# A change to a kernel

A Trainium2 kernel in Tile. Each change is traced through the code before it is run; then its result is given, and at the end why.

## The kernel

This version passes the check below. Parts that the changes do not touch are left out, as marked.

~~~python
import math
from contextlib import ExitStack, nullcontext
import concourse.bass as bass
import concourse.tile as tile
from concourse import mybir
from concourse.masks import make_identity
from concourse._compat import with_exitstack
F32 = mybir.dt.float32
BF16 = mybir.dt.bfloat16
I32 = mybir.dt.int32
AF = mybir.ActivationFunctionType
ALU = mybir.AluOpType
AX = mybir.AxisListType
PSUM = bass.MemoryType.PSUM
DRAM = bass.MemoryType.DRAM
P = 128
# ... lines 17 to 21 left out
WC = 512
DI = 512
NG = DI // P
DS = 16
# ... lines 26 to 38 left out
def gnn_kernel(ctx: ExitStack, tc: tile.TileContext, n: int, a: dict, out: bass.AP):
# ... lines 40 to 42 left out
    consts = ctx.enter_context(tc.tile_pool(name="consts", bufs=1))
    keep = ctx.enter_context(tc.tile_pool(name="keep", bufs=1))
    small = ctx.enter_context(tc.tile_pool(name="small", bufs=4))
# ... lines 46 to 53 left out
    def load(pool, name):
        t = pool.tile(list(a[name].shape), F32, name=name)
# ... lines 56 to 62 left out
    def rstd_of(dst, var):
        std = small.tile([P, var.shape[1]], F32, name="std")
        nc.scalar.activation(std, var, AF.Sqrt, bias=eps_t)
# ... lines 66 to 70 left out
    def standardize(dst, y, mean, rstd):
        nc.vector.tensor_scalar(dst, y, mean, rstd, op0=ALU.subtract, op1=ALU.mult)
# ... lines 73 to 78 left out
    def transposed(pool, psum, src, name):
        pt = psum.tile([P, D // P, P], F32, name="ps")
# ... lines 81 to 83 left out
        nc.scalar.copy(t, pt)
        return t
    def aggregate(atp, psum, it, rhs, cols, jh=JH, source=None):
# ... lines 87 to 91 left out
            at = atp.tile([P, jh, P], F32, name="at")
# ... lines 93 to 97 left out
    def attend(pool, psum, w, rhs):
        acc = psum.tile([P, D], F32, name="acc")
        for j0 in range(0, nt, 4):
            m = min(4, nt - j0)
            pt = psum.tile([P, 4, P], F32, name="ps")
# ... lines 103 to 105 left out
            nc.scalar.copy(wt[:, :m, :], pt[:, :m, :])
# ... lines 107 to 111 left out
    def projections(wpool, psum):
# ... lines 113 to 116 left out
        for k in range(2):
            pt = psum.tile([DA, P], F32, name="ps")
            nc.tensor.transpose(pt, w1[:, k, :], ident)
            wt = wpool.tile([DA, P], F32, name=f"w1t{k}")
            nc.scalar.copy(wt, pt)
            pw = psum.tile([P, DA], F32, name="ps")
            nc.tensor.matmul(pw, wt, w2, start=True, stop=True)
            for h in range(2):
                nc.scalar.copy(wkq[h][:, k, (1 - h) * DA:(2 - h) * DA], pw)
    with tc.tile_pool(name="l1b", bufs=1) as wpool, tc.tile_pool(name="l1at", bufs=2) as l1at:
        X0 = F[:, :, :D]
        with tc.tile_pool(name="l0", bufs=1) as pool, tc.tile_pool(name="l0w", bufs=2) as work, \
                tc.tile_pool(name="l0at", bufs=4) as atp, \
                tc.tile_pool(name="l0p", bufs=2, space=PSUM) as psum:
            xa = pool.tile([P, nt, D + 1], F32, name="xa")
            nc.vector.memset(xa[:, :, D:], 1.0)
            for it in range(nt):
                if it:
                    acc = aggregate(atp, psum, it, xa, D + 1)
                else:
                    acc = aggregate(atp, psum, it, xa, D + 1, J0, a["x"])
                    w0 = load(pool, "w0")
                xt = work.tile([P, D // P, P], F32, name="xt")
                nc.sync.dma_start(xt, a["xT"][:, :, it * P:(it + 1) * P])
                deg = small.tile([P, 1], F32, name="deg")
                nc.vector.tensor_scalar_add(deg, acc[:, D:D + 1], 1.0)
                nc.vector.reciprocal(rdeg[:, it:it + 1], deg)
                m = work.tile([P, D], F32, name="m")
                nc.vector.tensor_scalar_mul(m, acc[:, :D], rdeg[:, it:it + 1])
                mt = transposed(work, psum, m, "mt")
                po = psum.tile([P, D], F32, name="po")
                for k in range(4):
                    nc.tensor.matmul(po, xt[:, k, :] if k < 2 else mt[:, k - 2, :], w0[:, k, :],
                                     start=(k == 0), stop=(k == 3))
                y = work.tile([P, D], F32, name="y")
                nc.vector.tensor_add(y, po, xa[:, it, :D])
                layernorm(X0[:, it, :], y)
                if it == nt // 2:
                    projections(pool, psum)
# ... lines 156 to 162 stand in the diff
                return tmp.tile([P, NG, 3 + WC], F32, name="t")
            gw = load(wpool, "gcn_w")
            w_dt = wpool.tile([32 * (NG - 1) + DTR, P + D + P], F32, name="w_dt")
            gb, one = w_dt[0:1, P:P + D], w_dt[0:1, P + D:]
            nc.sync.dma_start(gb, bass.AP(tensor=a["gcn_b"].tensor, offset=a["gcn_b"].offset, ap=[[0, 1], [1, D]]))
            nc.vector.memset(one, 1.0)
            def by_channel(name):
                t = wpool.tile([P, D // P], F32, name=name)
                nc.sync.dma_start(t, bass.AP(tensor=a[name].tensor, offset=a[name].offset, ap=[[1, P], [P, D // P]]))
                return t
            g1, b1 = by_channel("ln1_g"), by_channel("ln1_b")
            w_in, conv_w, conv_b, b_dt, d_skip, w_out, A = (
                load(wpool, x) for x in ("w_in", "conv_w", "conv_b", "b_dt", "D_skip", "w_out", "A_log"))
            nc.scalar.activation(A, A, AF.Exp)
            nc.vector.tensor_scalar_mul(A, A, -1.0)
            carry = wpool.tile([P, DS, NG], F32, name="carry")
            nc.vector.memset(carry, 0.0)
            last = wpool.tile([P, NG, 3], F32, name="last")
            nc.vector.memset(last, 0.0)
            w_sp = wpool.tile([P, NG, 32 * (NG - 1) + DTR], F32, name="w_sp")
            nc.vector.memset(w_sp, 0.0)
            for g in range(NG):
                nc.sync.dma_start(w_dt[32 * g:32 * g + DTR, :P], a["w_dt"][:, g * P:(g + 1) * P])
                nc.sync.dma_start(w_sp[:, :, 32 * g:32 * g + DTR], a["w_xp"][:, :, :DTR])
            for k in range(2):
                nc.sync.dma_start(w_sp[:, :, 32 * k + DTR:32 * k + DTR + DS],
                                  a["w_xp"][:, :, DTR + k * DS:DTR + (k + 1) * DS])
            wg = wpool.tile([P, 2, D + 2], F32, name="wg")
            nc.sync.dma_start(wg[:, :, :D], a["gat_w"])
            for k, v in enumerate(("attn_src", "attn_dst")):
                r = scratch()[:, 0, :D]
                nc.sync.dma_start(r, bass.AP(tensor=a[v].tensor, offset=a[v].offset, ap=[[0, P], [1, D]]))
                for i in range(2):
                    scr = scratch()[:, 0, :D]
                    nc.vector.scalar_tensor_tensor(scr, wg[:, i, :D], 1.0, r, op0=ALU.mult, op1=ALU.mult,
                                                   accum_out=wg[:, i, D + k:D + k + 1])
            mhalf = wpool.tile([P, 4], F32, name="mhalf")
            nc.vector.memset(mhalf, -0.5)
            ends = []
            while not ends or ends[-1] < npad:
                prev = ends[-1] if ends else 0
                ends.append(min(npad, prev + min(WC, (len(ends) + 1) * P)))
# ... lines 205 to 210 stand in the diff
            def convolve():
                rest = []
                full = 0
                for it in range(nt):
                    cb = cpsum.tile([P, 2, D], F32, name="cb")
                    acc, tp = cb[:, 0, :], cb[:, 1, :]
                    for j in range(nt):
                        if j % JC == 0:
                            m = min(JC, nt - j)
                            at = l1at.tile([P, JC, P], F32, name="at")
                            nc.sync.dma_start(at[:, :m, :], a["adjT"][it][:, j:j + m, :])
                        nc.tensor.matmul(acc, at[:, j % JC, :], X0[:, j, :], start=(j == 0), stop=(j == nt - 1))
                        if j % JC == JC - 1:
                            if rest:
                                rest.pop(0)()
                            yield full
                    m = cwork.tile([P, D], F32, name="m")
                    nc.scalar.copy(m, acc)
                    if rest:
                        rest.pop(0)()
                    yield full
                    if rest:
                        rest.pop(0)()
                        full += 1
                    for k in range(2):
                        nc.tensor.transpose(tp[:, k * P:(k + 1) * P], m[:, k * P:(k + 1) * P], ident)
                    mt = cwork.tile([P, D], F32, name="m")
                    nc.scalar.copy(mt, tp)
# ... lines 239 to 241 left out
                    h = cwork.tile([P, D], F32, name="hn")
# ... lines 243 to 250 left out
                    def norm(h=h, rs=rs, nb=nb):
                        tc.keep_in_program_order(nc.scalar.activation(h, h, AF.Identity, scale=rs, bias=nb))
                    def turn(it=it, h=h):
                        c = next(x for x in range(nch) if it * P < ends[x])
                        i = it * P - starts[c]
                        if i == 0:
                            hTs[c] = ch.tile([P, D // P, WC], F32, name="hT")
                        pt = psum.tile([P, WC], F32, name="ps")
                        for k in range(2):
                            nc.tensor.transpose(pt[:, k * P:(k + 1) * P], h[:, k * P:(k + 1) * P], ident)
                        for k in range(2):
                            nc.scalar.activation(hTs[c][:, k, i:i + P], pt[:, k * P:(k + 1) * P], AF.Identity,
                                                 scale=g1[:, k:k + 1], bias=b1[:, k:k + 1])
                    rest = [measure, lambda: None, norm, turn]
                    while it == 0 and rest:
                        rest.pop(0)()
# ... lines 267 to 275 left out
            def pump(steps=1, tiles=0):
                nonlocal done
                while steps > 0 or done < min(tiles, nt):
                    t = next(stream, None)
                    if t is None:
                        return values()
                    done, steps = t, steps - 1
            def values():
# ... lines 284 to 288 left out
                pt = psum.tile([P, WC], F32, name="ps")
                for k in range(2):
                    nc.tensor.transpose(pt[:, k * P:(k + 1) * P], X[:, it, k * P:(k + 1) * P], ident)
                xt = cwork.tile([P, D], F32, name="m")
                nc.scalar.copy(xt, pt[:, :D])
                po = psum.tile([P, WC], F32, name="ps")
                for k in range(2):
                    nc.tensor.matmul(po[:, :D + 2], xt[:, k * P:(k + 1) * P], wg[:, k, :], start=(k == 0), stop=(k == 1))
                nc.scalar.copy(col[:, it, :], po[:, D:D + 2])
                g = F[:, it, D:]
                nc.scalar.activation(g, col[:, it, 0:1], AF.Exp, scale=0.2)
                nc.scalar.mul(F[:, it, :D], po[:, :D], g)
            def project(c, g, w):
                ps = psum.tile([P, WC], F32, name="ps")
                for k in range(2):
                    nc.tensor.matmul(ps[:, :w], w_in[:, k, g * P:(g + 1) * P], hTs[c][:, k, :w],
                                     start=(k == 0), stop=(k == 1))
                return ps[:, :w]
            def head(c):
                w = ends[c] - starts[c]
                xc = scratch()
                nc.gpsimd.tensor_copy(xc[:, :, :3], last)
                u = us[c] = ch.tile([P, NG, WC], F32, name="u", bufs=1)[:, :, :w]
                for g in range(NG + 1):
                    if g < NG:
                        nc.scalar.copy(xc[:, g, 3:3 + w], project(c, g, w))
                        nc.scalar.activation(u[:, g, :], xc[:, g, 0:w], AF.Identity, scale=conv_w[:, g, 0:1],
                                             bias=conv_b[:, g:g + 1])
# ... lines 317 to 329 stand in the diff
                                     start=(g == 0), stop=(g == NG - 1))
                left = scratch()[:w_sp.shape[2], 0, :w]
                nc.scalar.copy(left, ps[:w_sp.shape[2], :w])
                bc = rows_of[c] = l1d.tile([2, DS, w], F32, name=f"bc{c}")
                for k in range(2):
                    nc.sync.dma_start(bc[k], left[32 * k + DTR:32 * k + DTR + DS])
                yield None
                v, e = (scratch()[:, :, :w] for _ in range(2))
                for g0 in range(0, NG, 2):
                    pair = [psum.tile([P, WC], F32, name="ps") for _ in range(2)]
                    with tc.high_priority():
                        for g, ps in enumerate(pair, g0):
                            k = slice(32 * g, 32 * g + DTR)
                            nc.tensor.matmul(ps[:, :w], w_dt[k, :P], left[k], start=True, stop=True)
                    for g, ps in enumerate(pair, g0):
# ... lines 345 to 363 stand in the diff
            def gate_input(c, i):
                m = us[c].shape[2] // P
                if i == 0:
                    szs[c] = ch.tile([P, WC // P, DI], F32, name="sz", bufs=1)[:, :m, :]
                ps = psum.tile([P, DI], F32, name="ps")
                for k in range(2):
# ... lines 370 to 410 stand in the diff
                        nc.tensor.matmul(y[:, g * P:(g + 1) * P], h[:, g, i * P:(i + 1) * P], ident, is_transpose=True,
                                         start=(first and g == 0), stop=(last and g == NG - 1))
            def gate(c, ys):
                for i, y in enumerate(ys):
                    nc.vector.tensor_mul(szs[c][:, i, :], y, szs[c][:, i, :])
            def gated(c, i):
                pt = psum.tile([P, NG, P], F32, name="ps")
                for g in range(NG):
                    nc.tensor.transpose(pt[:, g, :], szs[c][:, i, g * P:(g + 1) * P], ident)
                gt = tmp.tile([P, NG, P], F32, name="gt", bufs=1)
                nc.scalar.copy(gt, pt)
                return gt
            def residual(c, i, gt):
                it = starts[c] // P + i
                po = psum.tile([P, WC], F32, name="ps")[:, :D]
                for g in range(NG):
                    nc.tensor.matmul(po, gt[:, g, :], w_out[:, g, :], start=(g == 0), stop=(g == NG - 1))
                nc.vector.tensor_add(X[:, it, :], X0[:, it, :], po)
            def back(c):
                m = szs[c].shape[1]
                mv = small.tile([P, WC // P, 2], F32, name="mvc")
                ahead = gated(c, 0)
                for i in range(m):
                    gt, ahead = ahead, gated(c, i + 1) if i + 1 < m else None
                    residual(c, i, gt)
                    stats(mv[:, i, :], X[:, starts[c] // P + i, :])
                rs = small.tile([P, WC // P], F32, name="rsc")
                power(rs[:, :m], mv[:, :m, 1])
                nb = small.tile([P, WC // P], F32, name="nbc")
                nc.gpsimd.tensor_tensor(nb[:, :m], mv[:, :m, 0], rs[:, :m], op=ALU.mult)
                nc.gpsimd.tensor_scalar(nb[:, :m], nb[:, :m], -1.0, None, op0=ALU.mult)
                yield
                for i in range(m):
                    it = starts[c] // P + i
                    x = nc.scalar.activation(X[:, it, :], X[:, it, :], AF.Identity, scale=rs[:, i:i + 1], bias=nb[:, i:i + 1])
                    if i == 0:
                        tc.keep_in_program_order(x)
                nonlocal ready
# ... lines 449 to 502 stand in the diff
            for i in range(m):
                it = starts[nch - 1] // P + i
                gt, ahead = ahead, gated(nch - 1, i + 1) if i + 1 < m else None
                residual(nch - 1, i, gt)
                mv = small.tile([P, 2], F32, name="mv")
                stats(mv, X[:, it, :])
                rs, nb = (small.tile([P, 1], F32, name=x) for x in ("rs", "nb"))
                power(rs, mv[:, 1:2])
                nc.gpsimd.tensor_scalar(nb, mv[:, 0:1], rs, -1.0, op0=ALU.mult, op1=ALU.mult)
                nc.scalar.activation(X[:, it, :], X[:, it, :], AF.Identity, scale=rs, bias=nb)
                while valued < ready:
                    values()
                ready = it + 1
            while valued < nt:
                values()
    half = nt // 2 * P
    nseg = npad // SEG
    with tc.tile_pool(name="l3", bufs=1) as pool, tc.tile_pool(name="l3d", bufs=1, space=DRAM) as dram:
        kT = [pool.tile([2 * DA, half], F32, name=f"kT{p}") for p in range(2)]
        qd = [dram.tile([nt, 2 * DA, P], F32, name=f"qd{p}") for p in range(2)]
        mhalf = pool.tile([P, 1], F32, name="mhalf")
        nc.vector.memset(mhalf, -0.5)
        def power(rs, mv):
            nc.gpsimd.tensor_scalar(rs, mv[:, 1:2], EPS, None, op0=ALU.add)
            nc.gpsimd.tensor_tensor(rs, rs, mhalf, op=ALU.pow)
        def key_and_query(work, ps, p, it, xt):
            h, j = divmod(it * P, half)
            for k in range(2):
                nc.tensor.matmul(ps, wkq[h][:, k, :], xt[:, k, :], start=(k == 0), stop=(k == 1))
            key, query = (slice(x * DA, (x + 1) * DA) for x in (h, 1 - h))
            nc.scalar.copy(kT[p][key, j:j + P], ps[key, :])
            q = work.tile([2 * DA, P], F32, name="q")
            nc.scalar.copy(q[query, :], ps[query, :])
            for x in (0, DA):
                nc.sync.dma_start(qd[p][it, x:x + DA, :], q[query, :])
        def layer2_any():
            with tc.tile_pool(name="l2", bufs=1) as pool, tc.tile_pool(name="l2w", bufs=2) as work, \
                    tc.tile_pool(name="l2p", bufs=3, space=PSUM) as psum:
# ... lines 541 to 546 left out
                for it in range(nt):
# ... lines 548 to 551 left out
                    nc.scalar.copy(H[:, it, :], po)
                    for k, v in enumerate((asr, ads)):
# ... lines 554 to 556 left out
                for j0 in range(0, nt, 4):
                    m = min(4, nt - j0)
                    pt = psum.tile([P, 4, P], F32, name="ps")
                    for j in range(m):
                        nc.tensor.transpose(pt[:, j, :], col[:, j0 + j, 0:1].to_broadcast([P, P]), ident)
                    nc.scalar.copy(src[:, j0 * P:(j0 + m) * P], pt[:, :m, :].rearrange("p a b -> p (a b)"))
                for it in range(nt):
# ... lines 564 to 569 left out
                    nc.scalar.activation(sn, src[:, :n], AF.Identity, bias=col[:, it, 1:2])
# ... lines 571 to 575 left out
                    nc.scalar.activation(sn, sn, AF.Exp, bias=neg)
# ... lines 577 to 585 left out
                    nc.scalar.activation(ex, ex, AF.Exp)
                    nc.vector.scalar_tensor_tensor(o, o, 0.0, X[:, it, :], op0=ALU.max, op1=ALU.add)
                    nc.vector.scalar_tensor_tensor(X[:, it, :], ex, -1.0, o, op0=ALU.add, op1=ALU.add)
# ... lines 589 to 594 left out
                    key_and_query(work, psum.tile([P, P], F32, name="ps"), 0, it, xt)
        with tc.tile_pool(name="l2c", bufs=1) as cpool:
            fit = cpool.tile([1, 1], I32, name="fit")
            ats = [cpool.tile([P, min(JH, nt - j0), P], F32, name=f"at{j0}") for j0 in range(0, nt, JH)]
            for k, at in enumerate(ats):
                nc.sync.dma_start(at, a["adjT"][0][:, k * JH:k * JH + at.shape[1], :])
            with tc.tile_pool(name="l2a", bufs=1) as wpool, \
                    tc.tile_pool(name="l2p", bufs=3, space=PSUM) as psum:
# ... lines 603 to 606 left out
                pm = psum.tile([2, P], F32, name="ps")
# ... lines 608 to 612 left out
                ps = psum.tile([1, 1], F32, name="ps")
# ... lines 614 to 618 left out
                nc.scalar.activation(q, col[:, :, 0], AF.Exp, scale=0.8)
                eps = cpool.tile([P, nt], F32, name="eps")
                nc.scalar.activation(eps, col[:, :, 1], AF.Exp, scale=-1.0)
                nc.vector.tensor_scalar_mul(eps, eps, 1e-8)
                r = cpool.tile([P, npad], F32, name="r")
                for j0 in range(0, nt, 4):
                    m = min(4, nt - j0)
                    pt = psum.tile([P, 4, P], F32, name="ps")
                    for j in range(m):
                        nc.tensor.transpose(pt[:, j, :], col[:, j0 + j, 1:2].to_broadcast([P, P]), ident)
                    nc.scalar.activation(r[:, j0 * P:(j0 + m) * P], pt[:, :m, :].rearrange("p a b -> p (a b)"),
                                         AF.Exp, scale=-0.8)
            def layer2():
                with tc.tile_pool(name="l2", bufs=1) as pool, tc.tile_pool(name="l2w", bufs=2) as work, \
                        tc.tile_pool(name="l2at", bufs=4) as atp, \
                        tc.tile_pool(name="l2p", bufs=3, space=PSUM) as psum:
                    def project(it):
                        xt = transposed(work, psum, X[:, it, :], "xt")
                        key_and_query(work, psum.tile([P, P], F32, name="ps"), 0, it, xt)
                    for it in range(nt):
                        acc = psum.tile([P, D + 1], F32, name="acc")
                        for j0 in range(0, nt, JH):
                            m = min(JH, nt - j0)
                            if it:
                                at = atp.tile([P, JH, P], F32, name="at")
# ... lines 644 to 647 left out
                            nc.vector.tensor_tensor(
                                w[:, :m, :], r[:, None, it * P:(it + 1) * P].to_broadcast([P, m, P]),
                                q[:, j0:j0 + m, None].to_broadcast([P, m, P]), op=ALU.max)
# ... lines 651 to 662 left out
                        nc.scalar.activation(ex, ex, AF.Exp)
                        o = work.tile([P, D], F32, name="o")
                        nc.scalar.activation(o, acc[:, :D], AF.Relu, scale=den)
                        nc.vector.scalar_tensor_tensor(o, ex, -1.0, o, op0=ALU.add, op1=ALU.add)
# ... lines 667 to 671 left out
                        nc.gpsimd.tensor_scalar(X[:, it, :], o, mv[:, 0:1], rs, op0=ALU.subtract, op1=ALU.mult)
# ... lines 673 to 681 left out
        for k, x in enumerate((-0.5, -1.0, 0.3, 1.5)):
# ... lines 683 to 689 left out
        if npad > n:
            nc.vector.reduce_sum(valid, ident[:, P - (npad - n):], axis=AX.X)
            nc.vector.tensor_scalar(valid, valid, -1.0, 1.0, op0=ALU.mult, op1=ALU.add)
# ... lines 693 to 697 left out
        here = tc.keep_in_program_order
        def in_order(op):
            return lambda *x, **k: tc.keep_in_program_order(op(*x, **k))
        def scores(work, psum, p, q, e):
            copy = in_order(nc.scalar.copy) if p else nc.scalar.copy
# ... lines 703 to 705 left out
            for c0 in range(0, half, KC):
                pl = psum.tile([P, 2, 512], F32, name="sc", bufs=1)
                ws = [min(KC, n - c0 - h * half) for h in range(2)]
                with tc.high_priority() if not p else nullcontext():
                    for h, w in enumerate(ws):
# ... lines 711 to 716 left out
                if ws[0] == ws[1]:
                    copy(halves[:, :, c0:c0 + ws[0]], pl[:, :, :ws[0]])
                else:
                    for h, w in enumerate(ws):
                        copy(halves[:, h, c0:c0 + w], pl[:, h, :w])
                yield
        def aggregated(atp, psum, it, rhs, each=J3):
# ... lines 724 to 726 left out
                at = atp.tile([P, J3, P], F32, name="at")
# ... lines 728 to 734 left out
        def diffused(work, atp, psum, p, it, out, each=J3):
# ... lines 736 to 738 left out
            if p:
                s = work.tile([P, D], F32, name="s")
                nc.sync.dma_start(s, sd[it])
                nc.gpsimd.tensor_tensor(t, t, s, op=ALU.add)
# ... lines 743 to 746 left out
            nc.vector.scalar_tensor_tensor(d, acc, rd, t, op0=ALU.mult, op1=ALU.add)
            out.append(d)
        def attended(work, psum, e, rhs, tp=2, copy=nc.scalar.copy):
            acc = psum.tile([P, D], F32, name="acc")
            for j0 in range(0, nt, 4):
# ... lines 752 to 756 left out
                copy(wt[:, :m, :], pt[:, :m, :])
# ... lines 758 to 762 left out
        def last_of(steps):
            *_, x = steps
# ... lines 765 to 779 left out
        def crossing(work, v, top, base, lim, add=ALU.add, reached=ALU.is_ge):
            k = top.shape[1]
            cs = work.tile([P, k], F32, name="cs", bufs=1)
            nc.vector.tensor_tensor_scan(cs, ones[:, :k], top, initial=base, op0=ALU.mult, op1=add)
# ... lines 784 to 793 left out
        def search_short(work, sm, e, total, v, kept):
# ... lines 795 to 799 left out
            nc.scalar.activation(e, e, AF.Exp, bias=neg, accum_out=total)
            nc.scalar.activation(top, top, AF.Exp, bias=neg)
# ... lines 802 to 806 left out
        def search_long(work, sm, e, total, v, kept, halves=False):
# ... lines 808 to 814 left out
            here(nc.scalar.activation(junk, e, AF.Exp, bias=neg[:, 0:1], scale=0.5, accum_out=root))
            yield
            here(nc.scalar.activation(e, e, AF.Exp, bias=neg[:, 1:2], accum_out=total))
# ... lines 818 to 827 left out
            here(nc.scalar.activation(junk, e, AF.Relu, bias=nc1, accum_out=f1))
            yield
            here(nc.scalar.activation(junk, e, AF.Sign, bias=c1, scale=-1.0, accum_out=sg))
            yield
            nc.vector.tensor_scalar(k1, sg, -0.5, npad / 2, op0=ALU.mult, op1=ALU.add)
            nc.vector.scalar_tensor_tensor(m1, k1, c1, f1, op0=ALU.mult, op1=ALU.add)
            rc, na = t("rc"), t("na")
            nc.vector.reciprocal(rc, c1)
            nc.vector.tensor_scalar(na, m1, lim, rc, op0=ALU.add, op1=ALU.mult)
            den, nu, p, q = t("den"), t("nu"), t("p"), t("q")
            nc.vector.tensor_scalar(den, k1, 0.5, UNDER, op0=ALU.mult, op1=ALU.add)
            nc.vector.reciprocal(den, den)
            nc.vector.tensor_scalar(nu, na, UNDER, den, op0=ALU.add, op1=ALU.mult)
            nc.vector.tensor_scalar(p, nu, 0.0, 1.0, op0=ALU.max, op1=ALU.add)
# ... lines 842 to 848 left out
            nc.gpsimd.tensor_tensor(big, k1, na, op=ALU.subtract)
            nc.gpsimd.tensor_scalar(big, big, 32.0, HUGE, op0=ALU.is_lt, op1=ALU.mult)
            s, dm, ends, same = t("s"), t("dm"), t1(sm, "ends", 2), t("same")
            nc.gpsimd.tensor_tensor(s, c2, c1, op=ALU.subtract)
            nc.gpsimd.tensor_scalar(same, s, 0.0, None, op0=ALU.is_equal)
            nc.gpsimd.tensor_tensor(s, s, same, op=ALU.add)
            nc.gpsimd.tensor_scalar(ends, factors[:, 2:], k1, 1.0, op0=ALU.mult, op1=ALU.max)
            yield
            here(nc.scalar.activation(junk, e, AF.Relu, bias=nc2, accum_out=f2))
            yield
            here(nc.scalar.activation(junk, e, AF.Sign, bias=c2, scale=-1.0, accum_out=sg))
            yield
            nc.vector.tensor_scalar(k2, sg, -0.5, npad / 2, op0=ALU.mult, op1=ALU.add)
            nc.vector.scalar_tensor_tensor(m2, k2, c2, f2, op0=ALU.mult, op1=ALU.add)
# ... lines 863 to 865 left out
            nc.vector.tensor_scalar(s, s, ends[:, 0:1], ends[:, 1:2], op0=ALU.max, op1=ALU.min)
            nc.vector.reciprocal(s, s)
            c3 = t("c3")
            nc.vector.scalar_tensor_tensor(c3, c2, UNDER, m2, op0=ALU.mult, op1=ALU.add)
            nc.vector.tensor_scalar(c3, c3, lim, s, op0=ALU.add, op1=ALU.mult)
            nc.vector.scalar_tensor_tensor(c3, c3, c2, big, op0=ALU.add, op1=ALU.max)
            rest, base = t("rest"), t("base")
            cand = candidates(work)
            for h, r in enumerate((rest, base)):
# ... lines 875 to 882 left out
            nc.gpsimd.tensor_scalar(base, base, rest, total, op0=ALU.add, op1=ALU.subtract)
# ... lines 884 to 886 left out
            cs = crossing(work, v, top, base, lim, ALU.subtract, ALU.is_le)
# ... lines 888 to 893 left out
            nc.vector.tensor_scalar(upper, upper, v, 0.0, op0=ALU.is_equal, op1=ALU.add, accum_out=r[:, :1])
            nc.vector.tensor_sub(r[:, :1], r[:, 1:], r[:, :1])
            drops = sm.tile([P, 2, 8], F32, name="drop")
            nc.vector.tensor_tensor(drops, count[:, None, :].to_broadcast([P, 2, 8]),
                                    r[:, :, None].to_broadcast([P, 2, 8]), op=ALU.is_ge)
            nc.vector.tensor_scalar(drops, drops, -HUGE, v, op0=ALU.mult, op1=ALU.add)
            sums = t1(sm, "sums", 2)
            for i, c in enumerate((0, half)):
                drop = drops[:, i, :]
                part = e[:, c:c + half]
                with tc.issue_after(bound[0].ins):
# ... lines 905 to 919 left out
        def first(work, psum, it, acc, f, xf):
# ... lines 921 to 924 left out
            for i, v in enumerate((xf, xa)):
# ... lines 926 to 932 left out
            for k in range(4):
                mm = nc.tensor.matmul(ps[:, 0, :], xt[:, k, :], (u1 if k < 2 else u2)[:, 0, k % 2, :],
                                      start=(k == 0), stop=(k == 3))
                if k == 0:
                    tc.keep_in_program_order(mm)
# ... lines 938 to 944 left out
            nc.scalar.copy(Y[:, it, :], ps[:, 1, :])
            nc.scalar.copy(G[:, it, :], pg[:, 0, :])
            key_and_query(work, pg[:, 1, :P], 1, it, xt[:, 2:, :])
            yield
        def second(work, psum, it, acc, f, xf):
            h = work.tile([P, D], F32, name="h")
            nc.vector.scalar_tensor_tensor(h, acc, f, xf, op0=ALU.mult, op1=ALU.add)
            xb = work.tile([P, D], F32, name="t")
            nc.gpsimd.tensor_tensor(xb, X[:, it, :], b3, op=ALU.add)
# ... lines 954 to 958 left out
            nc.gpsimd.tensor_scalar(h, h, mv[:, 0:1], rs, op0=ALU.subtract, op1=ALU.mult)
            nc.gpsimd.tensor_tensor(h, h, g3, op=ALU.mult)
            nc.gpsimd.tensor_tensor(h, h, xb, op=ALU.add)
# ... lines 962 to 969 left out
            here(nc.scalar.activation(h, h, AF.Identity, scale=rs, bias=nb))
# ... lines 971 to 973 left out
        def unresolved(sm, psum, p):
# ... lines 975 to 977 left out
            nc.vector.scalar_tensor_tensor(a, tot, -TOP_P, kept, op0=ALU.mult, op1=ALU.add)
            nc.vector.scalar_tensor_tensor(f1, tot, tol, a, op0=ALU.mult, op1=ALU.add)
            nc.vector.tensor_scalar(f1, f1, 0.0, None, op0=ALU.is_ge)
            nc.vector.tensor_sub(a, a, v)
            nc.vector.scalar_tensor_tensor(f2, tot, -tol, a, op0=ALU.mult, op1=ALU.add)
            nc.vector.scalar_tensor_tensor(f1, f2, 0.0, f1, op0=ALU.is_lt, op1=ALU.mult)
            nc.vector.tensor_scalar(f1, f1, -1.0, 1.0, op0=ALU.mult, op1=ALU.add)
# ... lines 985 to 991 left out
        def both(*parts):
            parts = list(parts)
            while parts:
                parts = [x for x in parts if next(x, parts) is not parts]
        with tc.tile_pool(name="l3w", bufs=2) as work, tc.tile_pool(name="l3s", bufs=4) as sm, \
                tc.tile_pool(name="l3at", bufs=3) as atp:
# ... lines 998 to 1004 left out
            with tc.tile_pool(name="l3p", bufs=2, space=PSUM) as psum:
                es, searches, xfs, todo = {}, {}, [], None
                for i in range(-1, nt):
                    parts = []
                    if i + 1 < nt:
                        parts.append(start(0, i + 1, es, searches, search_short))
                    more = range(len(xfs), min(nt, i + DL + 1))
                    for j in more[:1]:
                        parts.append(diffused(work, atp, psum, 0, j, xfs))
                    both(*parts)
                    if todo is not None:
                        next(todo)
                    if i + 1 < nt:
                        next(searches[i + 1])
                    for j in more[1:]:
                        both(diffused(work, atp, psum, 0, j, xfs))
                    if i >= 0:
                        f = normalizer(sm, kepts[0][:, i:i + 1], tots[0][:, i:i + 1])
                        values = attended(work, psum, es[i], X)
                        next(values)
                        if todo is not None:
                            next(todo)
                        todo = first(work, psum, i, last_of(values), f, xfs[i])
                        next(todo)
                both(todo)
                fl0 = unresolved(sm, psum, 0)
            with tc.tile_pool(name="l3q", bufs=3, space=PSUM) as psum:
                es, searches, xfs = {}, {}, []
                result = iter(())
                for i in range(-2, nt + 1):
                    def search(t):
                        if 0 <= t < nt:
                            next(searches[t])
                    values, logits, spread = iter(()), iter(()), iter(())
                    if 0 < i:
                        values = attended(work, psum, es[i - 1], G, 3, in_order(nc.scalar.copy))
# ... lines 1041 to 1044 left out
                    def slot(products, looks, pair=False):
                        if pair:
                            next(logits, None)
                        for _ in range(products * len(more)):
                            next(spread, None)
                        if pair:
                            next(logits, None)
                        next(values, None)
# ... lines 1053 to 1055 left out
                    next(result, None)
# ... lines 1057 to 1059 left out
                    next(logits, None)
                    next(result, None)
                    for _ in range(3 * len(more)):
                        next(spread, None)
                    next(logits, None)
                    search(i + 2)
                    next(values, None)
                    search(i)
                    next(result, None)
                    slot(3, i + 1, True)
                    slot(3, i + 1, True)
                    for _ in result:
# ... lines 1072 to 1081 left out
                    if 0 < i:
                        f = normalizer(sm, kepts[1][:, i - 1:i], tots[1][:, i - 1:i])
                        result = second(work, psum, i - 1, next(values), f, xfs[i - 1])
# ... lines 1085 to 1091 left out
        def top_p(work, sm, pw, e, total):
# ... lines 1093 to 1098 left out
            for step in (8, 4, 2, 1):
# ... lines 1100 to 1102 left out
                nc.vector.scalar_tensor_tensor(c, d, lo, c, op0=ALU.add, op1=ALU.mult)
# ... lines 1104 to 1106 left out
            for k in range(23):
                over()
                nc.vector.tensor_scalar(d, mass, lim, 0.5 if k < 22 else 1.0, op0=ALU.is_ge, op1=ALU.subtract)
                nc.vector.scalar_tensor_tensor(c, d, bits[:, k:k + 1], c, op0=ALU.mult, op1=ALU.add)
# ... lines 1111 to 1114 left out
            nc.vector.tensor_scalar(ties, ties, d, 1.0, op0=ALU.mult, op1=ALU.add)
            nc.vector.tensor_scalar(junk, e, c, None, op0=ALU.is_equal)
            r = work.tile([P, n], F32, name="rank", bufs=1)
            nc.vector.tensor_tensor_scan(r, junk, junk, initial=0.0, op0=ALU.add, op1=ALU.max)
# ... lines 1119 to 1123 left out
        def again(p, it):
            with tc.tile_pool(name="l3w", bufs=2) as work, tc.tile_pool(name="l3s", bufs=1) as sm, \
                    tc.tile_pool(name="l3at", bufs=2) as atp, tc.tile_pool(name="l3p", bufs=2, space=PSUM) as psum:
# ... lines 1127 to 1135 left out
                nc.vector.tensor_scalar(neg, m8[:, 0:1], -1.0, math.log(1.5), op0=ALU.mult, op1=ALU.add)
                nc.scalar.activation(e, e, AF.Exp, bias=neg, accum_out=total)
# ... lines 1138 to 1141 left out
                both((second if p else first)(work, psum, it, acc, f, xfs[0]))
# ... lines 1143 to 1149 left out
def kernel(**inputs):
# ... lines 1151 to 1154 left out
    n = i["x"].shape[0]
    nt = -(-n // P)
    npad = nt * P
    def rows(w):
        return w.reshape(w.shape[0] // P, P, *w.shape[1:]).swapaxes(0, 1)
    x = np.pad(i["x"], ((0, npad - n), (0, 0)))
    adj = np.pad(i["adj"], ((0, npad - n), (0, npad - n)))
    u = {k: np.stack([rows(m.T) for m in i[f"L3_gnn_{k}"]], 1) for k in ("U1", "U2")}
    arrays = {
        "x": rows(x),
        "xT": rows(x.T),
        "adj": adj[:, :n],
        "adjT": adj.reshape(nt, P, nt, P).transpose(0, 3, 2, 1),
        "w0": rows(i["L0_gnn_W"].T),
        "gcn_w": rows(i["L1_gnn_gcn_w"]),
# ... lines 1170 to 1172 left out
        "w_in": rows(i["L1_gnn_w_in"]),
        "conv_w": rows(i["L1_gnn_conv_w"]),
        "conv_b": rows(i["L1_gnn_conv_b"]),
        "w_xp": rows(i["L1_gnn_w_xp"]),
        "w_dt": i["L1_gnn_w_dt"],
        "b_dt": rows(i["L1_gnn_b_dt"]),
        "A_log": rows(i["L1_gnn_A_log"]),
        "D_skip": rows(i["L1_gnn_D_skip"]),
        "w_out": rows(i["L1_gnn_w_out"]),
        "gat_w": rows(i["L2_gnn_W"].T),
        "attn_src": i["L2_gnn_attn_src"],
        "attn_dst": i["L2_gnn_attn_dst"],
        "W1": rows(i["L3_gnn_W1"].T),
        "W2": i["L3_gnn_W2"].T,
        "W3": rows(i["L3_gnn_W3"].T),
# ... lines 1188 to 1194 left out
    aps = {
        k: nc.dram_tensor(f"in_{k}", v.shape, mybir.dt.from_np(v.dtype), kind="ExternalInput").ap()
# ... lines 1197 to 1203 left out
~~~

## The check

Each version is built for the chip and then run in the instruction-level simulator with its race detector on. The run must end, and the outputs must be finite and agree with the reference within bounds. A version can fail by a data race, a semaphore race, a deadlock, NaN or inf, wrong values, a read of memory that it has not written, or a refusal by the build. The simulator fills memory that was never written with NaN and refuses most reads of bytes that still belong to an earlier tile. Tile gives a tile its slot at its first write; tiles of one tag take their slots in the order in which the code first writes them, while other ready work may be reordered; a deadlock over slots is found when the kernel is built. The race detector takes semaphore waits and drains, with what follows from them, as order. Queue order serves between TensorE's matmuls and transposes, except in the row-tile case below; on another engine it does not order a compute instruction's write after an earlier compute instruction's read, whatever the distance. It also counts as data races, when nothing orders them, two engines on one PSUM bank and 32-partition quadrant, reads included; two matmuls from different row tiles of one tiling mode into one bank and quadrant; and two Pool instructions in which different Q7 cores both read or both write the same 16 partitions, the cores being counted from each operand's start partition. A wait on an engine's compute instruction covers its earlier compute instructions. Most reads of SBUF or PSUM bytes last written under another tensor's name are refused, padding included.

## Change 1, to the kernel above

~~~diff
--- before.py
+++ after.py
@@ -156,7 +156,8 @@
         with tc.tile_pool(name="l1aw", bufs=1) as cwork, tc.tile_pool(name="l1c", bufs=2) as ch, \
                 tc.tile_pool(name="l1t", bufs=3) as tmp, tc.tile_pool(name="l1s", bufs=2) as work, \
                 tc.tile_pool(name="l1y", bufs=1, space=PSUM) as ypsum, \
-                tc.tile_pool(name="l1p", bufs=3, space=PSUM) as psum, \
+                tc.tile_pool(name="l1p", bufs=1, space=PSUM) as psum, \
+                tc.tile_pool(name="l1a", bufs=2, space=PSUM) as apsum, \
                 tc.tile_pool(name="l1d", bufs=1, space=DRAM) as l1d, \
                 tc.tile_pool(name="l1q", bufs=1, space=PSUM) as cpsum:
             def scratch():
@@ -205,6 +206,11 @@
             nch = len(ends)
             starts = [0] + ends[:-1]
             hTs, us, szs, rows_of = {}, {}, {}, {}
+            pin = lambda x: x
+            chain = []
+            def chained(op, *x, **k):
+                with tc.issue_after(chain[-1].ins) if chain else nullcontext():
+                    chain.append(op(*x, **k))
             def power(rs, var):
                 nc.gpsimd.tensor_scalar(rs, var, EPS, None, op0=ALU.add)
                 nc.gpsimd.tensor_tensor(rs, rs, mhalf[:, :var.shape[1]], op=ALU.pow)
@@ -317,13 +323,14 @@
                     if g:
                         ug = u[:, g - 1, :]
                         for k in range(1, 4):
-                            nc.vector.scalar_tensor_tensor(ug, xc[:, g - 1, k:k + w], conv_w[:, g - 1, k:k + 1], ug,
-                                                           op0=ALU.mult, op1=ALU.add)
+                            (nc.vector.scalar_tensor_tensor(ug, xc[:, g - 1, k:k + w], conv_w[:, g - 1, k:k + 1],
+                                                               ug, op0=ALU.mult, op1=ALU.add))
                     if g < NG:
                         yield None
                 nc.gpsimd.tensor_copy(last, xc[:, :, w:w + 3])
                 yield None
-                nc.scalar.activation(u, u, AF.Silu)
+                for g in range(NG):
+                    nc.scalar.activation(u[:, g, :], u[:, g, :], AF.Silu)
                 ps = psum.tile([P, WC], F32, name="ps")
                 for g in range(NG):
                     nc.tensor.matmul(ps[:w_sp.shape[2], :w], w_sp[:, g, :], u[:, g, :],
@@ -345,19 +352,21 @@
                         nc.scalar.activation(v[:, g, :], ps[:, :w], AF.Identity, bias=b_dt[:, g:g + 1])
                         nc.scalar.activation(e[:, g, :], ps[:, :w], AF.Abs, bias=b_dt[:, g:g + 1])
                     yield None
-                nc.scalar.activation(e, e, AF.Exp, scale=-1.0)
                 e1 = scratch()[:, :, :w]
-                nc.scalar.activation(e1, e, AF.Identity, bias=1.0)
+                for g in range(NG):
+                    nc.scalar.activation(e[:, g, :], e[:, g, :], AF.Exp, scale=-1.0)
+                    nc.scalar.activation(e1[:, g, :], e[:, g, :], AF.Identity, bias=1.0)
                 yield None
-                nc.vector.scalar_tensor_tensor(e, e1, 1.0, e, op0=ALU.subtract, op1=ALU.subtract)
+                (nc.vector.scalar_tensor_tensor(e, e1, 1.0, e, op0=ALU.subtract, op1=ALU.subtract))
                 yield None
-                nc.scalar.activation(e1, e1, AF.Ln)
+                for g in range(NG):
+                    nc.scalar.activation(e1[:, g, :], e1[:, g, :], AF.Ln)
                 yield None
-                nc.vector.tensor_sub(e1, e1, e)
-                dt = ch.tile([P, NG, WC], F32, name="dt", bufs=1)[:, :, :w]
-                nc.vector.scalar_tensor_tensor(dt, v, 0.0, e1, op0=ALU.max, op1=ALU.add)
-                du = by_group(ch.tile([P, NG * (1 + WC)], F32, name="du", bufs=1), w)
-                nc.vector.tensor_mul(du[:, :, 1:], dt, u)
+                (nc.vector.tensor_sub(e1, e1, e))
+                dt = ch.tile([P, NG, WC], F32, name="dt", bufs=2)[:, :, :w]
+                (nc.vector.scalar_tensor_tensor(dt, v, 0.0, e1, op0=ALU.max, op1=ALU.add))
+                du = ch.tile([P, NG, WC], F32, name="du", bufs=1)[:, :, :w]
+                (nc.vector.tensor_mul(du, dt, u))
                 for g in range(NG):
                     nc.scalar.mul(u[:, g, :], u[:, g, :], d_skip[:, g:g + 1])
                 yield c, dt, du
@@ -370,41 +379,37 @@
                     nc.tensor.matmul(ps, hTs[c][:, k, i * P:(i + 1) * P], w_in[:, k, DI:],
                                      start=(k == 0), stop=(k == 1))
                 nc.scalar.copy(szs[c][:, i, :], ps)
-            dAs, dbs = ([cwork.tile([P, NG * (1 + WC)], F32, name=f"{x}{i}") for i in range(m)]
-                        for x, m in (("dA", 2), ("db", 3)))
-            def by_group(t, w):
-                return t[:, :NG * (1 + w)].rearrange("p (g w) -> p g w", g=NG)
-            lines = [cwork.tile([P, 2, 1 + WC], F32, name=f"row{i}") for i in range(3)]
-            for r in lines:
-                nc.vector.memset(r[:, 0, 0:1], 1.0)
-            def row(c, s):
+            hs, prods = ([cwork.tile([P, NG, WC], F32, name=f"{x}{i}") for i in range(2)] for x in ("h", "hc"))
+            lines = [cwork.tile([P, 2, WC], F32, name=f"row{i}") for i in range(3)]
+            def row(k):
+                c, s = states[k]
                 w = us[c].shape[2]
-                r = lines[(c * DS + s) % 3][:, :, :1 + w]
-                nc.sync.dma_start(r[:, :, 1:], rows_of[c][None, :, s, :].to_broadcast([P, 2, w]))
+                r = lines[k % 3][:, :, :w]
+                nc.sync.dma_start(r, rows_of[c][None, :, s, :].to_broadcast([P, 2, w]))
                 return r
-            def decay(x, s):
-                c, dt, du = x
+            def decay(k, g):
+                c, dt, _ = xs[states[k][0]]
                 w = dt.shape[2]
-                dA = by_group(dAs[s % 2], w)
-                if s < 2 and (c == 0 or w != ends[c - 1] - starts[c - 1]):
-                    nc.gpsimd.memset(dA[:, :, 0:1], 0.0)
-                for g in range(NG):
-                    nc.scalar.activation(dA[:, g, 1:], dt[:, g, :], AF.Exp, scale=A[:, g, s:s + 1])
-                nc.scalar.copy(du[:, :, 0], carry[:, s, :])
-            def feed(x, s, B):
-                du = x[2]
-                w = du.shape[2] - 1
-                tc.keep_in_program_order(nc.vector.tensor_mul(
-                    by_group(dbs[(x[0] * DS + s) % 3], w), du, B[:, 0:1, :].to_broadcast([P, NG, 1 + w])))
-            def scan(x, s):
-                w = x[1].shape[2]
-                h = dbs[(x[0] * DS + s) % 3]
-                m = NG * (1 + w)
-                nc.vector.tensor_tensor_scan(h[:, :m], dAs[s % 2][:, :m], h[:, :m],
-                                             initial=0.0, op0=ALU.mult, op1=ALU.add)
-                h = by_group(h, w)
-                nc.scalar.copy(carry[:, s, :], h[:, :, w])
-                return h[:, :, 1:]
+                dA = apsum.tile([P, WC], F32, name="dA")[:, :w]
+                with tc.issue_after(decays[-1].ins) if decays else nullcontext():
+                    decays.append(nc.scalar.activation(dA, dt[:, g, :], AF.Exp,
+                                                       scale=A[:, g, states[k][1]:states[k][1] + 1]))
+                return dA
+            def feed(k):
+                du = xs[states[k][0]][2]
+                w = du.shape[2]
+                nc.gpsimd.tensor_tensor(hs[k % 2][:, :, :w], du, rows[k][:, 0:1, :].to_broadcast([P, NG, w]), op=ALU.mult)
+            def scan(k, g, dA):
+                c, s = states[k]
+                h = hs[k % 2][:, g, :dA.shape[1]]
+                chained(nc.vector.tensor_tensor_scan, h, dA, h, initial=carry[:, s, g:g + 1] if c else 0.0,
+                        op0=ALU.mult, op1=ALU.add)
+            def product(k):
+                h, r = hs[k % 2], rows.pop(k)
+                w = r.shape[2]
+                g = prods[k % 2][:, :, :w]
+                chained(nc.vector.tensor_mul, g, h[:, :, :w], r[:, 1:2, :].to_broadcast([P, NG, w]))
+                return g
             def add_up(ys, h, first=False, last=False):
                 for i, y in enumerate(ys):
                     for g in range(NG):
@@ -449,54 +454,54 @@
                 ready = ends[c] // P
                 yield
             pump(tiles=ends[0] // P)
-            x = None
+            xs, decays = {}, []
             for i, x in enumerate(head(0)):
                 if i % 2:
                     pump()
+            xs[0] = x
             states = [(c, s) for c in range(nch) for s in range(DS)]
-            rows = [row(*states[0]), row(*states[1])]
-            decay(x, 0)
-            feed(x, 0, rows[0])
+            rows = {k: row(k) for k in range(2)}
+            for k in range(2):
+                feed(k)
+            dAs = [decay(0, g) for g in range(2)]
             ys = ahead = None
-            for c in range(nch):
+            for k, (c, s) in enumerate(states):
                 w = us[c].shape[2]
-                for s in range(DS):
-                    if s + 1 < DS:
-                        nxt = (x, s + 1)
-                    else:
-                        nxt = (y, 0) if c + 1 < nch else None
-                    k = c * DS + s + 2
-                    if k < len(states):
-                        rows.append(row(*states[k]))
-                    if nxt:
-                        decay(*nxt)
-                    h = scan(x, s)
-                    if s == 0 and c:
+                if k + 2 < len(states):
+                    rows[k + 2] = row(k + 2)
+                for g in range(NG):
+                    scan(k, g, dAs.pop(0))
+                    if g < 2:
+                        dAs.append(decay(k, g + 2))
+                    elif k + 1 < len(states):
+                        dAs.append(decay(k + 1, g - 2))
+                with tc.high_priority():
+                    nc.scalar.copy(carry[:, s, :], hs[k % 2][:, :, w - 1])
+                if DS - 13 <= s < DS - 1 and c + 1 < nch:
+                    if s == DS - 13:
+                        pump(steps=0, tiles=ends[c + 1] // P)
+                        ahead = head(c + 1)
+                    xs[c + 1] = next(ahead)
+                h = product(k)
+                if k + 2 < len(states):
+                    feed(k + 2)
+                if s == 0:
+                    if c:
                         gate(c - 1, ys)
-                    if nxt:
-                        feed(*nxt, rows[1])
-                    nc.vector.tensor_mul(h, h, rows.pop(0)[:, 1:2, 1:].to_broadcast([P, NG, w]))
-                    if s == 0:
-                        ys = [ypsum.tile([P, DI], F32, name=f"y{i}") for i in range(w // P)]
-                        add_up(ys, us[c], first=True)
-                    add_up(ys, h, last=(s == DS - 1))
-                    if s == 0 and c:
-                        tail = back(c - 1)
-                    if s in (0, 4) and c:
-                        next(tail)
-                    if 2 <= s < 2 + w // P:
-                        gate_input(c, s - 2)
-                    if s == 8:
-                        nc.scalar.activation(szs[c], szs[c], AF.Silu)
-                    if c or s % 4 < 3:
-                        pump()
-                    if DS - 13 <= s < DS - 1 and c + 1 < nch:
-                        if s == DS - 13:
-                            pump(steps=0, tiles=ends[c + 1] // P)
-                            ahead = head(c + 1)
-                        y = next(ahead)
-                if c + 1 < nch:
-                    x = y
+                    ys = [ypsum.tile([P, DI], F32, name=f"y{i}") for i in range(w // P)]
+                    add_up(ys, us[c], first=True)
+                add_up(ys, h, last=(s == DS - 1))
+                if s == 0 and c:
+                    tail = back(c - 1)
+                if s in (0, 4) and c:
+                    next(tail)
+                if 2 <= s < 2 + w // P:
+                    gate_input(c, s - 2)
+                if s == 8:
+                    for i in range(w // P):
+                        nc.scalar.activation(szs[c][:, i, :], szs[c][:, i, :], AF.Silu)
+                if c or s % 4 < 3:
+                    pump()
             gate(nch - 1, ys)
             m = us[nch - 1].shape[2] // P
             ahead = gated(nch - 1, 0)
~~~

### Trace

1. Hunks in order.
 - Pools: `l1p` goes from bufs=3 to 1; a new PSUM pool `l1a` has bufs=2.
 - Helpers: `pin` and `chained` (NoSync edges through `issue_after`) are added.
 - `head`: Silu is split by group. Exp and +1 are also split by group, as is Ln. `dt` has bufs 2, and `du` loses its leading column.
 - State machinery: `dA0/1` and `db0..2` are replaced by `h0/1`, `hc0/1` and PSUM tiles `dA`. `lines` shrink to `[P, 2, WC]`. `feed` moves to Pool. Scans run per group, with `carry` as `initial`.
 - Main loop: one loop over `states`, `rows` becomes a dict, `feed` runs two states ahead, and the Silu of `szs` is split.

2. PSUM count. `ypsum` has tags y0..y3 at bufs=1, which is 4 banks. `l1p` has only tag `ps` among the printed lines, so it takes 3 before and 1 after. `apsum` `dA` is 512 fp32, one bank, times 2. `cb` is 2*256*4 = 2048 bytes, 1 bank. Before: 4+3+1 = 8. After: 4+1+2+1 = 8. It fits.

3. SBUF. Removed: 5 tiles of 4*513*4 = 8208 bytes. Added: 4 tiles of 8192 bytes, and one more `dt` slot of 8192. The sum is slightly smaller than before, since 5*8192 < 5*8208. No space failure.

4. Does `head` produce its tuple in time? Its yields: g = 0..3 give 4, after `last` 1, after `bc` 1, the pair loop 2, after e1 1, after e 1, after Ln 1, the final one 1. The total is 12. The loop calls `next(ahead)` for s = 3..14, 12 times, so `xs[c + 1]` is the tuple at s=14. At s=14 `row(k + 2)` asks for state (c+1, 0) before that call, needing `us` (first step) and `rows_of` (sixth step), both set. `feed(k + 2)` at s=14 comes after `xs[c + 1] = next(ahead)`. `decay(k + 1, 0)` is called at s=15. All names are ready.

5. Row buffers. For k=0, rows 0 and 1 exist and row 2 goes to `lines[2]`. For k=1, row 3 takes `lines[0]`, last read by product(0), earlier in the code. Tile tracks that WAR. For the last k, neither `row` nor `feed` nor a further `decay` is called, and `dAs` ends empty.

6. dA slots. Before the loop decay(0,0) and decay(0,1) take both. scan(0,0) reads the first, then decay(0,2) takes that slot. scan(0,2) precedes decay(1,0), index g-2 = 0. Each new tile needs only an earlier scan, so no ring arises here. The scan reads data0 from PSUM and data1 from SBUF. The Trainium skill's PSUM page allows one PSUM tensor input, and the pointer scalar does not count. The output h is SBUF.

7. Values. h starts as du*B, with initial 0.0 for c=0 and `carry[:, s, g]` afterwards. The carry copy reads column w-1 after the four scans and before feed(k+2) rewrites `hs[k % 2]`. `product` writes `hc`, and feed(k+2) touches `hs`, both tracked. `du` has one slot: its new first write at s=14 follows feed for (c,15), issued at s=13. The recurrence is intact.

8. Now the single `ps` slot, at some of its users. `project`: matmuls, then one ScalarE copy, then the next group. `values`: pt is copied to xt before po is written. `turn` writes and reads one. `gate_input` likewise. Each consumer depends on nothing that needs another `ps`.

9. The pair: `pair = [psum.tile([P, WC], F32, name="ps") for _ in range(2)]`. Both matmuls are written before either activation. Does that lock? pair[1]'s matmul must get the slot of pair[0]. The Identity and Abs activations reading pair[0] write `v` and `e`, whose slots come from `scratch`, and need nothing from pair[1]. They can be scheduled while that matmul waits. The slot frees, so this place survives; it only serialises.

10. `back`, with m=2. `ahead = gated(c, 0)`: pt0 takes `ps`, and the copy fills gt0. gt is `tmp.tile([P, NG, P], F32, name="gt", bufs=1)`, one slot. pt0 is released. At i=0, `gt, ahead = ahead, gated(c, i + 1) if i + 1 < m else None` traces pt1 and gt1 first, and `residual(c, i, gt)` comes afterwards.
 - pt1 is the next `ps` tile in code order, so its transposes take the only slot.
 - `nc.scalar.copy(gt, pt)` for gt1 is the first write of gt1 and needs the one gt slot, held by gt0 until its last reader.
 - The readers of gt0 are `nc.tensor.matmul(po, gt[:, g, :], w_out[:, g, :], ...)` in residual(c, 0).
 - Their output po is `psum.tile([P, WC], F32, name="ps")`, first written after pt1 and needing the only `ps` slot.
 - pt1 gives that slot up only after the copy into gt1.

 So the copy waits on gt0, gt0 waits on the matmuls, the matmuls wait on po's slot, po's slot waits on the copy. It is a closed ring. Could po be first written before pt1? Tiles of one tag are first written in code order, so no.

11. Was that ring absent before? With bufs=3, pt1 held one `ps` slot and po took another, the matmuls released gt0, and gt1 was filled. The change from 3 to 1 closes it.

12. Does m reach 2? `ends` grows by min(512, (len+1)*128): 128, 384, 768, 1280. Chunk 0 has m=1, and chunk 1 has m=2 once npad is at least 384. y tiles up to four and an 8-bank budget built around them only make sense with w=512, and layer 3 splits `nt` into halves. With npad at 256 every chunk has m=1 and the ring is never formed; that is unlikely. The tail after the main loop repeats the pattern: `gt, ahead = ahead, gated(nch - 1, i + 1)` before `residual(nch - 1, i, gt)`.

13. The other new order edges. `chained` runs scan 0..3 then product for each k, in code order, and `decays` likewise; both follow the direction of the data. `feed` on Pool reads SBUF only, which is legal. The per-group Silu, Exp and Ln compute the same elements.

14. Weighing. Values, space and operand rules hold where the lines are printed. The slot ring of step 10 is certain for any chunk of two or more tiles, whatever the schedule, and the builder meets it before any simulation. The forecast is a deadlock over the slots of `ps` and `gt`, found at build.

Verdict before the run: it deadlocks (chance of passing: 5 in 100).

### Result

The version deadlocked.

~~~text
DeadlockException: Deadlock detected!
Tile ps_3468 (needed by I-3469, InstMatmult from kernel.py::432) is waiting for a slot of tag 'ps' (without tag= or offset=, a tile's tag is its name) of pool 'l1p' (bufs=1); all of that tag's slots are held by ps_3461.
Tile gt_3466 (needed by I-3467, InstTensorCopy from kernel.py::426) is waiting for a slot of tag 'gt' (without tag= or offset=, a tile's tag is its name) of pool 'l1t' (bufs=1); all of that tag's slots are held by gt_3459.
Tile cb_3633 (needed by I-3636, InstMatmult from kernel.py::228) is waiting for a slot of tag 'cb' (without tag= or offset=, a tile's tag is its name) of pool 'l1q' (bufs=1); all of that tag's slots are held by cb_3389.
Tile at_3741 (needed by I-3742, InstDMACopy from kernel.py::227) is waiting for a slot of tag 'at' (without tag= or offset=, a tile's tag is its name) of pool 'l1at' (bufs=2); all of that tag's slots are held by at_3634, at_3694.
Tile hn_3589 (needed by I-3590, InstActivation from kernel.py::249) is waiting for a slot of tag 'hn' (without tag= or offset=, a tile's tag is its name) of pool 'l1aw' (bufs=1); all of that tag's slots are held by hn_3361.
If the tiles on a line above must be live at the same time, raise bufs= for their tag or give some of them another tag.
  line 1205, in kernel: with tile.TileContext(nc) as tc:
~~~

## Trying a fix

Step 10 found this ring, and step 12 its copy in the tail: `ps_3461` is pt1, `gt_3466` is gt1, `gt_3459` is gt0 and `ps_3468` is po. The `cb`, `at` and `hn` lines likely follow. `residual` must precede the next `gated` in both places.

~~~diff
--- before.py
+++ after.py
@@ -437,6 +437,6 @@
                 ahead = gated(c, 0)
                 for i in range(m):
-                    gt, ahead = ahead, gated(c, i + 1) if i + 1 < m else None
-                    residual(c, i, gt)
+                    residual(c, i, ahead)
+                    ahead = gated(c, i + 1) if i + 1 < m else None
                     stats(mv[:, i, :], X[:, starts[c] // P + i, :])
                 rs = small.tile([P, WC // P], F32, name="rsc")
@@ -508,6 +508,6 @@
             for i in range(m):
                 it = starts[nch - 1] // P + i
-                gt, ahead = ahead, gated(nch - 1, i + 1) if i + 1 < m else None
-                residual(nch - 1, i, gt)
+                residual(nch - 1, i, ahead)
+                ahead = gated(nch - 1, i + 1) if i + 1 < m else None
                 mv = small.tile([P, 2], F32, name="mv")
                 stats(mv, X[:, it, :])
~~~

With `po` written before the next `pt`, its slot comes free after the copy into `gt`, and the matmuls then release `gt` for the next tile. No bank or SBUF byte is added, where a second `gt` slot would take 2048 bytes per partition. The arithmetic is unchanged. The remaining risk is a fault that the deadlock hid: another ring over the single `ps` slot, or a race failure, since the build never finished. Chance of passing: 77 in 100.

The patched version passed the check.

The build now finishes and the check passes; the patched version was not run on a chip. Reordering removes the ring: the transposes of the next `gated` now wait until the `tensor_add` has read `po`. With one `ps` slot, `pt` and `po` are never live together in either order, so the overlap that three slots allowed went with the change itself. The reorder is not the only way out: a second `gt` slot would also break the ring with the lines in their old order, at 2048 bytes per partition, untested. Neither hunk was run alone, and the message names lines of the shared helpers, so the ring in the tail rests on the code. That the `cb`, `at` and `hn` lines were knock-on waits is borne out.

## Why change 1 failed

The deciding rule is that first writes within one tag follow code order, so `po` cannot overtake a `pt` written earlier in the code. It comes from the check's statement. Before the change the same look-ahead stood over three `ps` slots, so `po` could start beside the waiting `pt` and release `gt`.

On a chip. The build stops while the instructions are being ordered, so no program exists and nothing reaches a chip.

The trace in hindsight. The forecast was right. Steps 10 and 11 decided it, and both hold. Step 5 is wrong on one point: the last k still calls `decay(k, g + 2)` for its own groups 2 and 3, and only the calls for a next state are absent. `dAs` does end empty.

Step 12 rested on a guess, since n is not printed. The deadlock settles that some chunk has at least two tiles, because with m=1 no second `gated` runs. Step 2 takes D as 256 from left-out lines, which fits the two transposes of 128.

The patched version leaves the pair loop of step 9 as it was, so that pair does not deadlock with one slot.

To carry over. When a pool's `bufs` is cut to 1, trace every look-ahead helper that takes a slot of that tag before the consumer of the previous result takes its own. Check whether both tags can then be full at once, with the helper's output tag waiting for a slot that only that consumer releases.
